# A change to a kernel

A Trainium2 kernel in Tile. Each change is traced through the code before it is run; then its result is given, and at the end why.

## The inputs

From the reference program:

~~~python
kernel_name = 'mk_gnn_resnorm_d1_gnn_r8_e7dcf2'
_drawn_inputs = setup_inputs
def setup_inputs(seed: int=0):
    np.random.seed(seed)
    _w = jnp.asarray
    def _rec_inputs():
        import jax
        import jax.numpy as jnp
        _gk = jax.random.key(seed)
        x = -0.0008691 + 1 * jax.random.normal(jax.random.fold_in(_gk, 1), (12500, 128), jnp.float32)
        src = jax.random.randint(jax.random.fold_in(_gk, 2), (400000,), 0, 12500, jnp.int32)
        dst = jax.random.randint(jax.random.fold_in(_gk, 3), (400000,), 0, 12500, jnp.int32)
        _o = jnp.argsort(dst, stable=True)
        src = src[_o]
        dst = dst[_o]
        edge_type_2 = jax.random.randint(jax.random.fold_in(_gk, 12), (400000,), 0, 2, jnp.int32)
        return (x, src, dst, edge_type_2)
    x, src, dst, edge_type_2 = _rec_inputs()
    def _L0_gnn_setup():
        import jax, jax.numpy as jnp
        import numpy as np
        IN_DIM = 128
        OUT_DIM = 128
        N_NODES = 1250
        N_EDGES = 80000
        key = jax.random.key(seed)
        ks = jax.random.split(key, 9)
        X = jax.random.normal(ks[0], (N_NODES, IN_DIM), dtype=jnp.float32)
        edge_index = jax.random.randint(ks[1], (2, N_EDGES), 0, N_NODES, dtype=jnp.int64)
        edge_types = jax.random.randint(ks[2], (N_EDGES,), 0, 2, dtype=jnp.int64)
        s = 1.0 / np.sqrt(IN_DIM)
        W_data = jax.random.uniform(ks[3], (OUT_DIM, IN_DIM), minval=-s, maxval=s, dtype=jnp.float32)
        b_data = jax.random.uniform(ks[4], (OUT_DIM,), minval=-s, maxval=s, dtype=jnp.float32)
        W_control = jax.random.uniform(ks[5], (OUT_DIM, IN_DIM), minval=-s, maxval=s, dtype=jnp.float32)
        b_control = jax.random.uniform(ks[6], (OUT_DIM,), minval=-s, maxval=s, dtype=jnp.float32)
        W_self = jax.random.uniform(ks[7], (OUT_DIM, IN_DIM), minval=-s, maxval=s, dtype=jnp.float32)
        b_self = jax.random.uniform(ks[8], (OUT_DIM,), minval=-s, maxval=s, dtype=jnp.float32)
        return {'X': X, 'edge_index': edge_index, 'edge_types': edge_types, 'W_data': W_data, 'b_data': b_data, 'W_control': W_control, 'b_control': b_control, 'W_self': W_self, 'b_self': b_self}
    _L0_gnn_all = _L0_gnn_setup()
    _L0_gnn_in = {k: v for k, v in _L0_gnn_all.items() if k in ('W_data', 'b_data', 'W_control', 'b_control', 'W_self', 'b_self')}
    del _L0_gnn_all
    return {'x': x, 'src': src, 'dst': dst, 'edge_type_2': edge_type_2, 'L0_gnn_W_data': _L0_gnn_in['W_data'], 'L0_gnn_b_data': _L0_gnn_in['b_data'], 'L0_gnn_W_control': _L0_gnn_in['W_control'], 'L0_gnn_b_control': _L0_gnn_in['b_control'], 'L0_gnn_W_self': _L0_gnn_in['W_self'], 'L0_gnn_b_self': _L0_gnn_in['b_self']}
def setup_inputs(seed=0):
    import zlib
    import numpy as np
    out = dict(_drawn_inputs(seed))
    spreads = {}
    factors = {'L0_gnn_b_self': 3.344}
    for name, (base, spread) in spreads.items():
        noise = np.random.default_rng([zlib.crc32(name.encode()), seed]).standard_normal(out[name].shape)
        drawn = base * np.exp(spread * noise) if base else spread * noise
        out[name] = jnp.asarray(drawn.astype(out[name].dtype))
    for name, factor in factors.items():
        out[name] = (out[name] * factor).astype(out[name].dtype)
    return out
~~~

## The kernel

This version passes the check below. Parts that the changes do not touch are left out, as marked.

~~~python
from contextlib import ExitStack
import concourse.bass as bass
import concourse.tile as tile
from concourse import mybir
from concourse._compat import with_exitstack
from concourse.masks import make_identity
FP = mybir.dt.float32
BF = mybir.dt.bfloat16
I32 = mybir.dt.int32
AF = mybir.ActivationFunctionType
OP = mybir.AluOpType
AX = mybir.AxisListType
PSUM = bass.MemoryType.PSUM
DRAM = bass.MemoryType.DRAM
P = 128
D = 128
N = 12500
E = 400000
NC = E // P
GC = 125
NG = NC // GC
GN = P * GC * N // E
PC = (12, 11, 11, 11)
PB = 12
EC = 20
# ... lines 26 to 31 stand in the diff
EW = 88
AW = PW + DPC * (PB - 1)
WMAX = max(AW, EW)
M0 = 50
R = 640
CAP = 32
NBLK = -(-N // P)
NQ = 25
NCELL = 4 * NQ
OVF = 64
TOP = 7
SB = 4
ACC_ROWS = 99 * P
EPS = 1e-5
assert sum(PC) + NE * EC == GC and NC % GC == 0 and NBLK == NCELL - 2 and max(PC) == PB
@with_exitstack
def kernel_body(
    ctx: ExitStack,
    tc: tile.TileContext,
    x: bass.AP,
    src: bass.AP,
    dst: bass.AP,
    etype: bass.AP,
# ... lines 55 to 61 left out
):
    nc = tc.nc
    const = ctx.enter_context(tc.tile_pool(name="const", bufs=1))
# ... lines 65 to 68 left out
    wT = const.tile([P, 3, D], FP, name="wT")
    brow = const.tile([1, 3, D], FP, name="brow")
    bad = const.tile([1, 1], I32, name="bad")
    with ExitStack() as sx:
        short_path(sx, tc, const, ident, eps, wT, brow, bad, x, src, dst, etype,
                   (w_data, w_ctrl, w_self), (b_data, b_ctrl, b_self), out)
    off = nc.values_load(bad[0:1, 0:1], min_val=0, max_val=1)
    with tc.If(off > 0):
        with ExitStack() as sx:
            long_path(sx, tc, ident, eps, wT, brow, x, src, dst, etype, out)
def finish_rows(nc, fp, h, rows, k, eps, dest):
    st = fp.tile([P, 2, 6], FP, name="st")
    mv = fp.tile([P, 2, 2], FP, name="mv")
# ... lines 82 to 84 left out
    sd = fp.tile([P, 2], FP, name="sd")
    nc.scalar.activation(sd[:rows, :k], mv[:rows, :k, 1], AF.Sqrt, bias=eps[:rows])
    rs = fp.tile([P, 2], FP, name="rs")
    nc.vector.reciprocal(rs[:rows, :k], sd[:rows, :k])
    nm = fp.tile([P, 2], FP, name="nm")
    nc.vector.scalar_tensor_tensor(nm[:rows, :k], mv[:rows, :k, 0], -1.0, rs[:rows, :k], op0=OP.mult, op1=OP.mult)
    o = fp.tile([P, 2, D], FP, name="o")
# ... lines 92 to 96 left out
def merged(*streams):
    for _, _, u in sorted(((at, k, u) for k, us in enumerate(streams) for at, u in us), key=lambda t: t[:2]):
        u()
def evenly(units, a=0.0, b=1.0):
    return [(a + (b - a) * (k + 0.5) / len(units), u) for k, u in enumerate(units)]
def short_path(ctx, tc, const, ident, eps, wT, brow, bad, x, src, dst, etype, ws, bs, out):
    nc = tc.nc
    keep = ctx.enter_context(tc.tile_pool(name="keep", bufs=1))
    dram = ctx.enter_context(tc.tile_pool(name="dram", bufs=1, space=DRAM))
    scr = ctx.enter_context(tc.tile_pool(name="scr", bufs=3, space=DRAM))
    ld = ctx.enter_context(tc.tile_pool(name="ld", bufs=2))
    pre = ctx.enter_context(tc.tile_pool(name="pre", bufs=2))
    big = ctx.enter_context(tc.tile_pool(name="big", bufs=1))
    two = ctx.enter_context(tc.tile_pool(name="two", bufs=2))
    ps1 = ctx.enter_context(tc.tile_pool(name="ps1", bufs=1, space=PSUM))
    ps2 = ctx.enter_context(tc.tile_pool(name="ps2", bufs=2, space=PSUM))
    psg = ctx.enter_context(tc.tile_pool(name="psg", bufs=2, space=PSUM))
    def windows(g):
        c = g * GC
        for i, n in enumerate(PC):
            yield "p", i, c, n
            yield "e", i, c + n, EC
# ... lines 119 to 131 stand in the diff
            nc.sync.dma_start(
# ... lines 133 to 152 stand in the diff
    nc.vector.memset(bias, 0.0)
    for i, (w, b) in enumerate(zip(ws, bs)):
        nc.scalar.dma_start(out=wn[:, i, :], in_=w)
        row = b.rearrange("(o d) -> o d", o=1)
        nc.scalar.dma_start(out=brow[:, i, :], in_=row)
        for at in range(0, P, CAP) if i < 2 else ():
            nc.scalar.dma_start(out=bias[at:at + 1, i, :], in_=row)
        if i == 2:
            nc.scalar.dma_start(out=bias[1:2, 0, :], in_=row)
    def iota(shape, pattern, base, mult, name):
        t = tmp.tile([P] + shape, I32, name=name)
        nc.gpsimd.iota(t, pattern=pattern, base=base, channel_multiplier=mult)
        return t
    def table(n, base, name):
        t = keep.tile([P, n], BF, name=name)
        nc.vector.tensor_copy(t, iota([n], [[1, n]], base, 0, f"{name}_i"))
        return t
    cell_col = keep.tile([P, NCELL], BF, name="cell_col")
# ... lines 171 to 176 left out
    ident_b = keep.tile([P, P], BF, name="ident_b")
    nc.vector.tensor_copy(ident_b, ident)
    lane_f = keep.tile([P, 1], FP, name="lane_f")
    nc.vector.tensor_copy(lane_f, iota([1], [[0, 1]], 0, 1, "i3"))
    zero = keep.tile([P, 1], FP, name="zero")
    nc.vector.memset(zero, 0.0)
    start1 = keep.tile([P, 1], FP, name="start1")
    nc.vector.tensor_single_scalar(start1, lane_f, 1.0, op=OP.is_equal)
    tri = keep.tile([P, EC, EC], BF, name="tri")
    nc.vector.tensor_scalar(tri, iota([EC, EC], [[1, EC], [-1, EC]], 0, 0, "i4"), 0.0, None, op0=OP.is_gt)
    slot_col = keep.tile([P, TOP, OVF], BF, name="slot_col")
    nc.vector.tensor_copy(slot_col, iota([TOP, OVF], [[-1, TOP], [1, OVF]], 0, 0, "i5"))
    ltri = keep.tile([P, 4, P], BF, name="ltri")
    free, own = iota([4, P], [[P // 4, 4], [1, P]], 0, 0, "i6"), iota([4], [[P // 4, 4]], 0, 1, "i7")
    own_f = tmp.tile([P, 4], FP, name="own_f")
# ... lines 192 to 195 left out
        nc.vector.tensor_scalar(ltri[:, a, :], free[:, a, :], own_f[:, a:a + 1], None, op0=OP.is_gt)
    one_col = keep.tile([P, P], BF, name="one_col")
    nc.vector.memset(one_col, 0.0)
    nc.vector.memset(one_col[:, 0:1], 1.0)
    scale = keep.tile([1, 2, P], BF, name="scale")
    nc.vector.memset(scale[:, 0, :], 128.0)
    nc.vector.memset(scale[:, 1, :], 1.0)
    worst = keep.tile([P, 3, P], FP, name="worst")
# ... lines 204 to 209 stand in the diff
    halves_b = tmp.tile([1, 2, NG * NWIN], BF, name="halves_b")
    nc.vector.tensor_copy(halves_b, halves)
    fin0 = ps1.tile([P, 512], FP, name="fin")
    for i in range(2):
        nc.tensor.matmul(fin0[:, :NG * NWIN], scale[:, i, :], halves_b[:, i, :], start=(i == 0), stop=(i == 1))
    node0 = keep.tile([P, NG, NWIN], FP, name="node0")
    nc.vector.tensor_copy(node0, fin0[:, :NG * NWIN].rearrange("p (g w) -> p g w", w=NWIN))
    near = keep.tile([rows_p, NG], FP, name="near")
    from_i = tmp.tile([rows_p, 1], I32, name="from_i")
    from_f = tmp.tile([rows_p, 1], FP, name="from_f")
    nc.gpsimd.iota(from_i, pattern=[[0, 1]], base=-PAD, channel_multiplier=DPC)
    nc.vector.tensor_copy(from_f, from_i)
    for k in range(1, NE):
        ge = raw[f"ge{k}"] = tmp.tile([rows_p, 1], FP, name=f"ge{k}")
        nc.vector.tensor_scalar(
            ge, from_f, float(DPC * PB * k - PAD), float(-DPC * PB), op0=OP.is_ge, op1=OP.mult
        )
    for k in range(1, NE):
        nc.vector.tensor_add(from_f, from_f, raw.pop(f"ge{k}"))
    nc.vector.tensor_scalar(near, near_i, from_f, None, op0=OP.add)
    place = tmp.tile([1, 2, NG, NWIN], FP, name="place")
# ... lines 231 to 238 stand in the diff
    nc.vector.tensor_reduce(worst[0:1, 2, 0:1], place[:, 0].rearrange("o g w -> o (g w)"), AX.X, OP.max)
    wps = ps1.tile([P, 512], FP, name="fin")
    for i in range(3):
        nc.tensor.transpose(wps[:, i * D:(i + 1) * D], wn[:, i, :], ident)
    nc.scalar.copy(wT, wps[:, :3 * D].rearrange("p (i d) -> p i d", d=D))
    codes = {}
    def code_of(rel, typ, width, k, kind):
        rows, n = rel.shape
        w = worst[:rows, k, :n]
        nc.vector.scalar_tensor_tensor(w, rel, float(1 - width), w, op0=OP.add, op1=OP.max)
        nc.vector.scalar_tensor_tensor(w, rel, -1.0, w, op0=OP.mult, op1=OP.max)
        second = pre.tile([rows, n], FP, name=f"{kind}sec")
        nc.vector.tensor_scalar(second, typ, 0.0, float(width), op0=OP.not_equal, op1=OP.mult)
        code = pre.tile([rows, n], FP, name=f"{kind}code")
# ... lines 253 to 259 stand in the diff
        s, d, t = raw.pop(("p", g))
        n = rows_p
        sf = pre.tile([n, P], FP, name="psf")
        rel = pre.tile([n, P], FP, name="prel")
        def first():
            nc.vector.tensor_copy(sf, s)
            nc.vector.tensor_scalar(rel, d, near[:, g:g + 1], None, op0=OP.subtract)
            codes["n", g] = code_of(rel, t, PW, 0, "p")
        def then():
# ... lines 269 to 280 stand in the diff
            cs = slice(i * EC, (i + 1) * EC)
            nc.vector.tensor_scalar(rel[:, cs], d[:, cs], node0[:, g, 2 * i + 1:2 * i + 2], None, op0=OP.subtract)
        code = code_of(rel, t, EW, 1, "e")
        parts = pre.tile([P, 2, n], I32, name="parts")
        nc.vector.tensor_single_scalar(parts[:, 0, :], s, 7, op=OP.logical_shift_right)
        nc.vector.tensor_single_scalar(parts[:, 1, :], s, 127, op=OP.bitwise_and)
        blk = pre.tile([P, n], BF, name="blk")
        nc.scalar.copy(blk, parts[:, 0, :])
# ... lines 289 to 331 stand in the diff
        shape = [rows, n, width // 2, 2]
        nc.vector.tensor_tensor(
            sel.rearrange("p n (w t) -> p n w t", t=2),
            col[:rows].rearrange("p (o w t) -> p o w t", o=1, t=2).to_broadcast(shape),
            code2.rearrange("p n (o t) -> p n o t", o=1).to_broadcast(shape),
            op=OP.is_equal,
        )
        return sel
    def give_slots(w):
        g, i = divmod(w, NE)
        blk, blk2, node2, code2, pk = (t[:, i * EC:(i + 1) * EC] for t in codes["e", g])
        s = {}
        def block_matrix():
            O = two.tile([P, EC * NCELL + P - NCELL], BF, name="O")
            nc.vector.memset(O[:, EC * NCELL:], 0.0)
            s["held"] = O
            s["O"] = O[:, :EC * NCELL].rearrange("p (c j) -> p c j", j=NCELL)
            select(s["O"], cell_col, blk2)
        def same_lane():
            eq = big.tile([P, EC, EC], BF, name="eq")
            shape = [P, EC, EC // 2, 2]
            nc.vector.tensor_tensor(
                eq.rearrange("p a (b t) -> p a b t", t=2),
                blk2.rearrange("p a (o t) -> p a o t", o=1).to_broadcast(shape),
                blk.rearrange("p (o b t) -> p o b t", o=1, t=2).to_broadcast(shape),
# ... lines 357 to 359 left out
            s["lane"] = two.tile([P, EC], FP, name="lane")
            nc.vector.tensor_reduce(s["lane"], eq, AX.X, OP.add)
        def before():
            rk = s["rk"] = ps1.tile([P, 512], FP, name="rk")
            cols = rk[:, :CQ * NCELL].rearrange("p (c j) -> p c j", j=NCELL)
            for a in range(4):
                cells = slice(a * NQ, (a + 1) * NQ)
                for j in range(0, EC, CQ):
                    nc.tensor.matmul(
                        cols[:, :, cells], ltri[:, a, :], s["O"][:, j:j + CQ, cells],
                        start=(a == 0 and j == 0), stop=(j == EC - CQ), skip_group_check=True,
                    )
        def ranks():
            ahead = two.tile([P, NCELL], BF, name="ahead")
            with nc.allow_low_precision(reason="whole numbers; those over 256 need not be exact"):
                nc.vector.tensor_reduce(
                    ahead, s["rk"][:, :CQ * NCELL].rearrange("p (c j) -> p j c", j=NCELL), AX.X, OP.add
                )
            prod = big.tile([P, EC, NCELL], BF, name="prod")
            nc.vector.tensor_tensor(
                prod, s["O"], ahead.rearrange("p (o j) -> p o j", o=1).to_broadcast([P, EC, NCELL]), op=OP.mult
            )
            h = NCELL // 2
            half = big.tile([P, EC, h], BF, name="half")
            nc.vector.tensor_add(half, prod[:, :, :h], prod[:, :, h:])
            nc.vector.tensor_add(half[:, :, :h - 26], half[:, :, :h - 26], half[:, :, 26:])
            found = two.tile([P, EC], FP, name="found")
            nc.vector.tensor_reduce(found, half[:, :, :26], AX.X, OP.add)
            rank = s["rank"] = two.tile([P, EC, 2], BF, name="rank")
            for t in range(2):
                nc.vector.tensor_add(rank[:, :, t], found, s["lane"])
        def over():
            key = two.tile([P, EC], FP, name="key")
# ... lines 393 to 395 left out
            full = two.tile([P, 8], FP, name="full")
# ... lines 397 to 399 left out
            top_i = two.tile([P, 8], I32, name="top_i")
            nc.vector.tensor_copy(top_i, top)
            bits = two.tile([P, 3, 8], I32, name="bits")
# ... lines 403 to 407 left out
            s["bits"] = two.tile([P, 3, 8], BF, name="bits_b")
            nc.scalar.copy(s["bits"], bits)
        def rank_matrix():
            rm = select(big.tile([P, EC, CAP], BF, name="rm"), rank_col, s["rank"])
            rv = s["rv"] = two.tile([P, EC, 2, CAP], BF, name="rv")
            shape = [P, EC, CAP // 2, 2]
            for v, val in enumerate((node2, code2)):
                nc.vector.tensor_tensor(
                    rv[:, :, v, :].rearrange("p c (r t) -> p c r t", t=2),
                    rm.rearrange("p c (r t) -> p c r t", t=2),
                    val.rearrange("p c (o t) -> p c o t", o=1).to_broadcast(shape),
                    op=OP.mult,
                )
        def over_before():
            nc.tensor.matmul(s["rk"][:, 500:501], ltri[:, 0, :], over_n[:, w:w + 1], start=True, stop=True)
        def over_matrix():
            om = s["om"] = two.tile([P, TOP, OVF], BF, name="om", bufs=1)
            nc.vector.tensor_scalar(om, slot_col, s["rk"][:, 500:501], None, op0=OP.is_equal)
        def put():
            for c in range(EC):
                nc.tensor.matmul(
                    s["rk"][:, :2 * CAP], s["held"][:, c * NCELL:c * NCELL + P], s["rv"][:, c].rearrange("p v r -> p (v r)"),
                    start=(c == 0), stop=(c == EC - 1), skip_group_check=True,
                )
        def spread():
            cell = s["cell"] = two.tile([P, 2 * CAP], BF, name="cell")
            nc.scalar.copy(cell, s["rk"][:, :2 * CAP])
            there = scr.tile([NCELL, CAP], BF, name="there")
            nc.sync.dma_start(out=there[:, :], in_=cell[:NCELL, :CAP])
            pick = s["pick"] = two.tile([P, NCELL, CAP], BF, name="pick")
            nc.sync.dma_start(
                out=pick.rearrange("p j r -> p (j r)"),
                in_=there.rearrange("(o j) r -> o (j r)", o=1).to_broadcast([P, NCELL * CAP]),
            )
        def turn_codes():
# ... lines 443 to 452 left out
        def keep_codes():
            rk = s["rk"]
            code = s["code"] = two.tile([P, NQ, 2], BF, name="code")
            for rows, q, at in ((P, slice(0, NQ), slice(100, 100 + NQ)), (OVF, slice(NQ - 1, NQ), slice(506, 507))):
                to = code[:rows, q]
                nc.scalar.copy(to, rk[:rows, at].rearrange("p (n o) -> p n o", o=1).to_broadcast(list(to.shape)))
            part = two.tile([OVF, 2], FP, name="part")
            nc.scalar.copy(part, rk[:OVF, 504:506])
# ... lines 461 to 476 stand in the diff
    def cells_of(ps, width, k):
        return ps[:, k * 2 * width:(k + 1) * 2 * width]
    def add_rows(out, msg, sel, start, stop):
        for j in range(3):
# ... lines 481 to 495 stand in the diff
        added.append(nc.vector.tensor_add(win, win, ps[:, :4 * wide].rearrange("p (a w) -> p a w", w=wide)[:, :, :width]))
    def gathered(g, i):
        n = PC[i]
        s = {}
        def choose():
            sel = sp.tile([P, n, 2 * PW], BF, name="psel")
            s["sel"] = select(sel, near_col, codes["p", g][1][:, i * PB:i * PB + n])
        def chunk(c):
            if c % SB == 0:
                s["msg"] = mp.tile([P, SB, 3 * D], BF, name="msg")
                for k in range(min(SB, n - c)):
                    nc.gpsimd.indirect_dma_start(
                        out=s["msg"][:, k, :], out_offset=None, in_=rows3[:, :],
                        in_offset=bass.IndirectOffsetOnAxis(
                            ap=codes["p", g][0][:, i * PB + c + k:i * PB + c + k + 1], axis=0
                        ),
                    )
            if c == 0:
                s["ps"] = sums()
                choose()
            sel = s["sel"][:, c].rearrange("p (t w) -> p t w", t=2)
            rows, cnt = (
                cells_of(s["ps"], AW, k).rearrange("p (t w) -> p t w", t=2)[:, :, DPC * c:DPC * c + PW] for k in range(2)
            )
            add_rows(rows, s["msg"][:, c % SB, :], sel, c == 0, c == n - 1)
            nc.tensor.matmul(cnt, one_col, sel, start=False, stop=(c == n - 1), skip_group_check=True)
            if c == n - 1:
                accumulate(g, 2 * i, s["ps"], AW, PW + DPC * (n - 1))
        return evenly([lambda c=c: chunk(c) for c in range(n)])
    def picked(w, tiled):
        g, i = divmod(w, NE)
        s = {"sel": {}, "msg": {}}
        per, pair = 4, 2
        def choose(q0, n=8):
            sel = select(sp.tile([P, n, 2 * EW], BF, name=f"esel{n}"), code_col, slots[w]["code"][:, q0:q0 + n])
            for k in range(n):
                s["sel"][q0 + k] = sel[:, k]
        def pick(ps, q, a0=0):
            for a in range(a0, 4):
                nc.tensor.matmul(
                    ps[CAP * a:CAP * (a + 1), :], slots[w]["pick"][:, a * NQ + q, :],
                    x3[:, 4 * q + a - a0].rearrange("p j d -> p (j d)"), start=True, stop=True, skip_group_check=True,
                )
        def rows(q):
            ps = psg.tile([P, pair, 512], FP, name="got")
            msg = two.tile([P, pair, 3 * D], BF, name="emsg", bufs=5)
            for k in range(pair):
                pick(ps[:, k, :3 * D], q + k)
                s["msg"][q + k] = msg[:, k, :]
            nc.scalar.copy(msg, ps[:, :, :3 * D])
        def last_rows():
            q = NQ - 1
            ps = psg.tile([P, pair, 512], FP, name="got")
            msg = s["msg"][q] = two.tile([P, 3 * D], BF, name="last")
            pick(ps[:, 0, :3 * D], q, 2)
            nc.scalar.copy(msg[OVF:, :], ps[OVF:, 0, :3 * D])
            nc.gpsimd.indirect_dma_start(
                out=msg[:OVF, :], out_offset=None, in_=rows3[:, :],
                in_offset=bass.IndirectOffsetOnAxis(ap=slots[w]["idx"], axis=0),
            )
        def count(q):
            if q == 0:
                s["ps"] = sums()
            nc.tensor.matmul(
                cells_of(s["ps"], EW, 1)[CAP * (q % 4):CAP * (q % 4 + 1), :], one_col[:, :CAP], s["sel"][q],
                start=(q < 4), stop=(q + 4 >= NQ), skip_group_check=True,
            )
        def unit(t):
            if t < turns:
                for q in range(t * per, (t + 1) * per, pair):
                    rows(q)
            if t == 0:
                choose(0)
            if t == 1:
                choose(8)
            if t == 3:
                choose(16)
                choose(24, 1)
            if 0 < t < turns:
                for q in range((t - 1) * per, t * per if t < turns - 1 else NQ):
                    count(q)
            for u in tiled.get(t, []):
                u()
            if t == turns - 1:
                last_rows()
            if t > 0:
                for q in range((t - 1) * per, t * per if t < turns else NQ):
                    add_rows(cells_of(s["ps"], EW, 0), s["msg"].pop(q), s["sel"][q], False, q == NQ - 1)
            if t == turns:
# ... lines 585 to 609 stand in the diff
            ps = ps1.tile([P, 512], FP, name="fin")
            s["xT"] = fp.tile([P, 512], FP, name="xT", bufs=1)
            for i, (_, _, rows) in enumerate(tiles):
                nc.tensor.transpose(ps[:, i * P:i * P + rows], s["xs"][:rows, i, :], ident[:rows, :rows])
            for i, (_, _, rows) in enumerate(tiles):
                nc.scalar.copy(s["xT"][:, i * P:i * P + rows], ps[:, i * P:i * P + rows])
        def product(i):
            if i == 0:
                s["ph"] = ps1.tile([P, 512], FP, name="fin")
            _, c, rows = tiles[i]
            terms = [(s["xT"][:, i * P:i * P + rows], wT[:, 2, :])]
            terms += [(acc[g][:, t, c:c + rows], wT[:, t, :]) for t in range(2)]
            terms += [(acc[g][:, 2 + t, c:c + rows], bias[:, t, :]) for t in range(2)]
            for j, (left, right) in enumerate(terms):
                nc.tensor.matmul(
                    s["ph"][:rows, i * D:(i + 1) * D], left, right, start=(j == 0), stop=(j == len(terms) - 1)
                )
        def norm():
            h = s["h"] = fp.tile([P, 4, D], FP, name="h")
            st = fp.tile([P, 4, 6], FP, name="st")
            mv = s["mv"] = fp.tile([P, 4, 2], FP, name="mv")
            for i, (_, _, rows) in enumerate(tiles):
# ... lines 632 to 644 stand in the diff
            nc.vector.reciprocal(rs[:rows, :k], sd[:rows, :k])
            nm = fp.tile([P, 4], FP, name="nm")
            nc.vector.scalar_tensor_tensor(
                nm[:rows, :k], mv[:rows, :k, 0], -1.0, rs[:rows, :k], op0=OP.mult, op1=OP.mult
            )
            for i, (n, _, r) in enumerate(tiles):
                nc.scalar.activation(
                    h[:r, i, :], h[:r, i, :], AF.Identity, bias=nm[:r, i:i + 1], scale=rs[:r, i:i + 1]
                )
                nc.sync.dma_start(out=out[n:n + r, :], in_=h[:r, i, :])
        return [begin, turn] + [lambda i=i: product(i) for i in range(k)] + [norm, write]
    pairs = NG * NE
    begun = {}
# ... lines 658 to 694 stand in the diff
    nc.vector.tensor_reduce(far[:, :3], worst, AX.X, OP.max)
    nc.vector.tensor_reduce(far[:, 3:4], over_n, AX.X, OP.max)
    nc.vector.tensor_scalar(far[:, 3:4], far[:, 3:4], float(TOP), None, op0=OP.subtract)
    pf = ps1.tile([P, 512], FP, name="fin")
    nc.tensor.matmul(pf[:, :pairs], one_col, over_n, start=True, stop=True)
    nc.vector.tensor_reduce(far[:, 4:5], pf[:, :pairs], AX.X, OP.max)
    nc.vector.tensor_scalar(far[:, 4:5], far[:, 4:5], float(OVF), None, op0=OP.subtract)
    nc.vector.tensor_single_scalar(far, far, 0.0, op=OP.is_gt)
    nc.tensor.transpose(pf[:5, 128:128 + P], far, ident)
    most4 = keep.tile([5, 1], FP, name="most4")
    nc.vector.tensor_reduce(most4, pf[:5, 128:128 + P], AX.X, OP.max)
    nc.tensor.transpose(pf[:1, 256:261], most4, ident[:5, :5])
    one_i = keep.tile([1, 1], FP, name="one_i")
    nc.vector.tensor_reduce(one_i, pf[:1, 256:261], AX.X, OP.max)
    nc.vector.tensor_copy(bad, one_i)
def long_path(ctx, tc, ident, eps, wT, brow, x, src, dst, etype, out):
    nc = tc.nc
    dram = ctx.enter_context(tc.tile_pool(name="dram", bufs=1, space=DRAM))
    lc = ctx.enter_context(tc.tile_pool(name="lconst", bufs=1))
    lw = ctx.enter_context(tc.tile_pool(name="lwork", bufs=3))
    lps = ctx.enter_context(tc.tile_pool(name="lps", bufs=1, space=PSUM))
    blocks = [(t, min(2, N // P - t), P) for t in range(0, N // P, 2)] + [(N // P, 1, N % P)]
    table = dram.tile([2 * N, D], FP, name="table")
    acc = dram.tile([ACC_ROWS, D], FP, name="acc")
    zeros = lc.tile([P, 33 * D], FP, name="zeros")
    nc.vector.memset(zeros, 0.0)
    acc_z = acc.rearrange("(p r) d -> p (r d)", p=P)
    for i in range(3):
        nc.sync.dma_start(out=acc_z[:, i * 33 * D:(i + 1) * 33 * D], in_=zeros)
    ones = lc.tile([1, P], FP, name="lones")
    nc.vector.memset(ones, 1.0)
    before = lc.tile([P, P], FP, name="before")
    nc.vector.memset(before, 1.0)
    nc.gpsimd.affine_select(
        out=before, in_=before, pattern=[[-1, P]], compare_op=OP.is_gt, fill=0.0, base=0, channel_multiplier=1
    )
    spare_i = lc.tile([P, 1], I32, name="spare_i")
    nc.gpsimd.iota(spare_i, pattern=[[0, 1]], base=N, channel_multiplier=1)
    spare = lc.tile([P, 1], FP, name="spare")
    nc.vector.tensor_copy(spare, spare_i)
    def rows_T(t, k, rows):
        xt = lw.tile([P, 2, D], FP, name="lx")
        n0, nn = t * P, (k - 1) * P + rows
        nc.scalar.dma_start(out=xt[:rows, :k, :], in_=x[n0:n0 + nn, :].rearrange("(k p) d -> p k d", p=rows))
        pT = lps.tile([P, 2, P], FP, name="lpT")
        for i in range(k):
            nc.tensor.transpose(pT[:, i, :rows], xt[:rows, i, :], ident[:rows, :rows])
        xT = lw.tile([P, 2, P], FP, name="lxT")
        nc.scalar.copy(xT[:, :k, :rows], pT[:, :k, :rows])
        return xt, xT
    table2 = table.rearrange("(n t) d -> n (t d)", t=2)
    for t, k, rows in blocks:
        n0, nn = t * P, (k - 1) * P + rows
        _, xT = rows_T(t, k, rows)
        y = lw.tile([P, 2, 2 * D], FP, name="y")
        for i in range(k):
            pY = lps.tile([P, 2 * D], FP, name="pY")
            nc.tensor.matmul(pY[:rows, :], xT[:, i, :rows], wT[:, 0:2, :], start=True, stop=False)
            nc.tensor.matmul(pY[:rows, :], ones[:, :rows], brow[:, 0:2, :], start=False, stop=True)
            nc.scalar.copy(y[:rows, i, :], pY[:rows, :])
# ... lines 755 to 760 left out
    with tc.For_i(0, NC, 1) as c:
# ... lines 762 to 771 left out
        msg = lw.tile([P, D], FP, name="lmsg")
# ... lines 773 to 783 left out
        to = lw.tile([P, 1], I32, name="to")
        nc.vector.tensor_scalar(to, dup, away, d_f, op0=OP.mult, op1=OP.add)
        pm = lps.tile([P, D], FP, name="pm")
        nc.tensor.matmul(pm, same, msg, start=True, stop=True)
# ... lines 788 to 795 left out
    for t, k, rows in blocks:
        n0, nn = t * P, (k - 1) * P + rows
        at = lambda a: a[n0:n0 + nn, :].rearrange("(k p) d -> p k d", p=rows)
        xt, xT = rows_T(t, k, rows)
# ... lines 800 to 815 left out
def kernel(**inputs):
# ... lines 817 to 821 left out
    for name in _INS:
        a = _np.ascontiguousarray(inputs[name])
        arrays[f"in_{name}_dram"] = a
        args.append(
            nc.dram_tensor(f"in_{name}_dram", a.shape, mybir.dt.from_np(a.dtype), kind="ExternalInput").ap()
        )
    args.append(nc.dram_tensor("out_0_dram", (N, D), FP, kind="ExternalOutput").ap())
# ... lines 829 to 832 left out
~~~

## The check

Each version is built for the chip and then run in the instruction-level simulator with its race detector on. The run must end, and the outputs must be finite and agree with the reference within bounds. A version can fail by a data race, a semaphore race, a deadlock, NaN or inf, wrong values, a read of memory that it has not written, or a refusal by the build. The simulator fills memory that was never written with NaN and refuses most reads of bytes that still belong to an earlier tile. Tile gives a tile its slot at its first write; tiles of one tag take their slots in the order in which the code first writes them, while other ready work may be reordered; a deadlock over slots is found when the kernel is built.

## Change 1, to the kernel above

~~~diff
--- before.py
+++ after.py
@@ -26,6 +26,7 @@
 CQ = 4
 NE = len(PC)
 NWIN = 2 * NE
+LAG = 2
 DPC = P * N // E
 PAD = 10
 PW = DPC + 2 * PAD
@@ -119,13 +120,40 @@
             c += n + EC
     def edges(a, c, n):
         return a[c * P:(c + n) * P].rearrange("(p c) -> p c", c=n)
+    rows_p = NE * PB
+    raw = {}
+    starts = {k: [c for kind, _, c, _ in windows(0) if kind == k] for k in "pe"}
+    assert all(b - a == 31 for k in "pe" for a, b in zip(starts[k][k == "p":], starts[k][1 + (k == "p"):]))
+    def load(g, kind):
+        names = ("src", "dst", "typ")
+        if kind == "e":
+            raw[kind, g] = [ld.tile([P, NE, EC], I32, name=f"e{name}") for name in names]
+            c = g * GC + starts["e"][0]
+            for t, a in zip(raw[kind, g], (src, dst, etype)):
+                at = a[c * P:(c + 31 * (NE - 1)) * P].rearrange("(i k) -> i k", k=31 * P)[:, :EC * P]
+                nc.sync.dma_start(out=t[:, :NE - 1, :], in_=at.rearrange("i (p c) -> p i c", c=EC))
+                nc.sync.dma_start(out=t[:, NE - 1, :], in_=edges(a, c + 31 * (NE - 1), EC))
+        else:
+            raw[kind, g] = [ld.tile([rows_p, P], I32, name=f"p{name}") for name in names]
+            c = g * GC
+            for t, a in zip(raw[kind, g], (src, dst, etype)):
+                nc.sync.dma_start(out=t[:PB, :], in_=a[c * P:(c + PB) * P].rearrange("(c p) -> c p", p=P))
+                for i in range(1, NE):
+                    b = c + starts["p"][i]
+                    nc.sync.dma_start(
+                        out=t[i * PB:(i + 1) * PB, :], in_=a[b * P:(b + PB) * P].rearrange("(c p) -> c p", p=P)
+                    )
     first_i = keep.tile([1, NG, NWIN], I32, name="first_i")
-    for i, (_, _, c, _) in enumerate(windows(0)):
-        nc.sync.dma_start(
-            out=first_i[:, :, i:i + 1],
-            in_=dst.rearrange("(o g e) -> o g e", o=1, g=NG)[:, :, c * P:c * P + 1],
-        )
-    rows_p = NE * PB
+    def load_first(kind):
+        for i, (k, _, c, _) in enumerate(windows(0)):
+            if k == kind:
+                nc.sync.dma_start(
+                    out=first_i[:, :, i:i + 1],
+                    in_=dst.rearrange("(o g e) -> o g e", o=1, g=NG)[:, :, c * P:c * P + 1],
+                )
+    load_first("e")
+    load(0, "e")
+    load_first("p")
     near_i = keep.tile([rows_p, NG], I32, name="near_i")
     for kind, i, c, _ in windows(0):
         if kind == "p":
@@ -133,20 +161,44 @@
                 out=near_i[i * PB:(i + 1) * PB, :],
                 in_=dst.rearrange("(o g e) -> o g e", o=1, g=NG)[:, :, c * P].to_broadcast([PB, NG]),
             )
-    raw = {}
-    def load(g):
-        raw["p", g] = [ld.tile([rows_p, P], I32, name=f"p{name}") for name in ("src", "dst", "typ")]
-        raw["e", g] = [ld.tile([P, NE * EC], I32, name=f"e{name}") for name in ("src", "dst", "typ")]
-        for kind, i, c, n in windows(g):
-            for t, a in zip(raw[kind, g], (src, dst, etype)):
-                if kind == "p":
-                    nc.sync.dma_start(
-                        out=t[i * PB:(i + 1) * PB, :], in_=a[c * P:(c + PB) * P].rearrange("(c p) -> c p", p=P)
-                    )
-                else:
-                    nc.sync.dma_start(out=t[:, i * EC:(i + 1) * EC], in_=edges(a, c, n))
-    load(0)
-    early = ExitStack()
+    load(0, "p")
+    early, pro = ExitStack(), ExitStack()
+    x3 = keep.tile([P, NBLK, 3, D], BF, name="x3")
+    rows3 = dram.tile([N, 3 * D], BF, name="rows3")
+    step = 14
+    def split_x(pool):
+        tiles, units = {}, []
+        pieces = [(b, min(step, NBLK - b), P) for b in range(0, NBLK, step)]
+        b, m, _ = pieces.pop()
+        pieces += [(b, m - 1, P), (b + m - 1, 1, N - (NBLK - 1) * P)]
+        def at(t, b, m, rows):
+            return t[b * P:b * P + (m - 1) * P + rows, :].rearrange("(k p) d -> p k d", p=rows)
+        def fetch(b, m, rows):
+            t = tiles[b] = pool.tile([P, step, D], FP, name="xt")[:rows, :m, :]
+            nc.scalar.dma_start(out=t, in_=at(x, b, m, rows))
+        def split(b, m, rows):
+            t = tiles.pop(b)
+            h, mm, lo = (x3[:rows, b:b + m, j, :] for j in range(3))
+            nc.scalar.copy(h, t)
+            nc.vector.tensor_sub(t, t, h)
+            nc.scalar.copy(mm, t)
+            nc.vector.tensor_sub(lo, t, mm)
+        def store():
+            for b, m, rows in pieces:
+                nc.sync.dma_start(
+                    out=at(rows3, b, m, rows), in_=x3[:rows, b:b + m].rearrange("p k j d -> p k (j d)")
+                )
+        ahead = 4
+        for p in pieces[:ahead]:
+            fetch(*p)
+        for k, p in enumerate(pieces):
+            def unit(k=k, p=p):
+                split(*p)
+                if k + ahead < len(pieces):
+                    fetch(*pieces[k + ahead])
+            units.append(unit)
+        return units, store
+    split_units, store_rows = split_x(pro.enter_context(tc.tile_pool(name="pro", bufs=4)))
     tmp = early.enter_context(tc.tile_pool(name="tmp", bufs=1))
     wn = tmp.tile([P, 3, D], FP, name="wn")
     bias = keep.tile([P, 2, D], FP, name="bias")
@@ -204,6 +256,7 @@
     nc.vector.memset(worst, 0.0)
     over_n = keep.tile([P, NG * NE], BF, name="over_n")
     halves = tmp.tile([1, 2, NG * NWIN], I32, name="halves")
+    nc.vector.memset(x3[:, NBLK - 1], 0.0)
     first = first_i.rearrange("o g w -> o (g w)")
     nc.vector.tensor_single_scalar(halves[:, 0, :], first, 7, op=OP.logical_shift_right)
     nc.vector.tensor_single_scalar(halves[:, 1, :], first, 127, op=OP.bitwise_and)
@@ -231,8 +284,12 @@
     ref = tmp.tile([1, NG, NE, 2], I32, name="ref")
     nc.gpsimd.iota(ref, pattern=[[GN, NG], [0, NE], [-PAD, 2]], base=PAD - M0, channel_multiplier=0)
     ref = ref.rearrange("o g e k -> o g (e k)")
+    least = tmp.tile([1, NG, NWIN], FP, name="least")
+    for i, (_, _, c, _) in enumerate(windows(0)):
+        nc.vector.memset(least[:, :, i:i + 1], float(max(0, c * DPC - PAD)))
     nc.vector.tensor_tensor(place[:, 0], first_i, ref, op=OP.subtract)
-    nc.vector.tensor_scalar(place[:, 1], place[:, 0], 0.0, float(R - WMAX), op0=OP.max, op1=OP.min)
+    nc.vector.tensor_tensor(place[:, 1], place[:, 0], least, op=OP.max)
+    nc.vector.tensor_scalar(place[:, 1], place[:, 1], float(R - WMAX), None, op0=OP.min)
     place_i = keep.tile([1, NG, NWIN], I32, name="place_i")
     nc.vector.tensor_copy(place_i, place[:, 1])
     nc.vector.tensor_tensor(place[:, 0], place[:, 0], place[:, 1], op=OP.not_equal)
@@ -253,7 +310,7 @@
         nc.vector.scalar_tensor_tensor(code, rel, 1.0 if kind == "e" else 0.0, second, op0=OP.add, op1=OP.add)
         return code
     def twice(name, t):
-        t2 = pre.tile(list(t.shape) + [2], BF, name=name)
+        t2 = pre.tile(list(t.shape) + [2], BF, name=name, bufs=3)
         nc.scalar.copy(t2, t.rearrange("p (n o) -> p n o", o=1).to_broadcast(list(t2.shape)))
         return t2
     def prep_p(g):
@@ -269,12 +326,12 @@
             ps = ps1.tile([P, 512], FP, name="fin")
             nc.tensor.transpose(ps[:, :n], sf, ident[:n, :n])
             nc.tensor.transpose(ps[:, 128:128 + n], codes.pop(("n", g)), ident[:n, :n])
-            idx = pre.tile([P, n], I32, name="pidx")
+            idx = pre.tile([P, n], I32, name="pidx", bufs=3)
             nc.scalar.copy(idx, ps[:, :n])
             codes["p", g] = (idx, twice("pcol2", ps[:, 128:128 + n]))
         return [first, then]
     def prep_e(g):
-        s, d, t = raw.pop(("e", g))
+        s, d, t = (a.rearrange("p i c -> p (i c)") for a in raw.pop(("e", g)))
         n = NE * EC
         rel = pre.tile([P, n], FP, name="erel")
         for i in range(NE):
@@ -289,43 +346,6 @@
         pk = pre.tile([P, n], FP, name="pk")
         nc.vector.scalar_tensor_tensor(pk, s, 256.0, code, op0=OP.mult, op1=OP.add)
         codes["e", g] = (blk, twice("blk2", parts[:, 0, :]), twice("node2", parts[:, 1, :]), twice("code2", code), pk)
-    prep_e(0)
-    for u in prep_p(0):
-        u()
-    x3 = keep.tile([P, NBLK, 3, D], BF, name="x3")
-    rows3 = dram.tile([N, 3 * D], BF, name="rows3")
-    nc.vector.memset(x3[:, NBLK - 1], 0.0)
-    with tc.tile_pool(name="pro", bufs=2) as pro:
-        step = 14
-        for b0 in range(0, NBLK, step):
-            k = min(step, NBLK - b0)
-            pieces = [(0, k, P)]
-            if b0 + k == NBLK:
-                pieces = [(0, k - 1, P), (k - 1, 1, N - (NBLK - 1) * P)]
-            xt = pro.tile([P, step, D], FP, name="xt")
-            rest = pro.tile([P, step, D], FP, name="rest", bufs=1)
-            for i, m, rows in pieces:
-                at = (b0 + i) * P
-                nc.scalar.dma_start(
-                    out=xt[:rows, i:i + m, :],
-                    in_=x[at:at + (m - 1) * P + rows, :].rearrange("(k p) d -> p k d", p=rows),
-                )
-            for i, m, rows in pieces:
-                a, r = xt[:rows, i:i + m, :], rest[:rows, i:i + m, :]
-                h, mm, lo = (x3[:rows, b0 + i:b0 + i + m, j, :] for j in range(3))
-                nc.scalar.copy(h, a)
-                nc.vector.tensor_sub(r, a, h)
-                nc.scalar.copy(mm, r)
-                nc.vector.tensor_sub(lo, r, mm)
-                at = (b0 + i) * P
-                nc.sync.dma_start(
-                    out=rows3[at:at + (m - 1) * P + rows, :].rearrange("(k p) d -> p k d", p=rows),
-                    in_=x3[:rows, b0 + i:b0 + i + m].rearrange("p k j d -> p k (j d)"),
-                )
-    early.close()
-    mp = ctx.enter_context(tc.tile_pool(name="msg", bufs=6))
-    sp = ctx.enter_context(tc.tile_pool(name="sel", bufs=2))
-    fp = ctx.enter_context(tc.tile_pool(name="fin", bufs=2))
     slots = {}
     def select(sel, col, code2):
         rows, n, width = sel.shape
@@ -461,16 +481,16 @@
             idx = two.tile([OVF, 1], I32, name="idx")
             nc.vector.scalar_tensor_tensor(idx, part[:, 0:1], 128.0, part[:, 1:2], op0=OP.mult, op1=OP.add)
             s["idx"] = idx
-        s["tiled"] = {4: [put, spread], 5: [turn_codes, keep_codes]}
+        s["tiled"] = {4: [put, spread, over_before], 6: [turn_codes, keep_codes]}
         return s, [(0.58, block_matrix), (0.66, same_lane)], [
-            (0.02, before), (0.16, ranks), (0.26, over), (0.3, rank_matrix), (0.38, over_before), (0.5, over_matrix),
+            (0.1, before), (0.2, ranks), (0.3, rank_matrix), (0.4, over), (0.75, over_matrix),
         ]
     def pick_matrix(w):
         def half(a, b):
             t = slots[w]["pick"][:, a:b].rearrange("p j r -> p (j r)")
             nc.vector.tensor_scalar(t, t, lane_f, None, op0=OP.is_equal)
         h = NCELL // 2
-        return [(0.45 + a / 1000, lambda a=a: half(a, a + h)) for a in range(0, NCELL, h)]
+        return [(0.6 + a / 1000, lambda a=a: half(a, a + h)) for a in range(0, NCELL, h)]
     acc, added = {}, []
     def sums():
         return ps2.tile([P, 512], FP, name="sums")
@@ -481,15 +501,24 @@
             nc.tensor.matmul(
                 out, msg[:, j * D:(j + 1) * D], sel, start=(start and j == 0), stop=stop, skip_group_check=True
             )
-    def accumulate(g, i, ps, wide, width):
+    lap = R - GN
+    def begin_acc(g):
         if g not in acc:
             acc[g] = fp.tile([P, 4, R], FP, name="acc")
-            lap = R - GN
-            for k, start in ((slice(0, 2), zero), (slice(2, 3), start1), (slice(3, 4), zero)):
-                clear = acc[g][:, k, lap if g else 0:]
-                nc.scalar.copy(clear, start.rearrange("p (o c) -> p o c", o=1).to_broadcast(list(clear.shape)))
-            if g:
-                nc.scalar.copy(acc[g][:, :, :lap], acc[g - 1][:, :, GN:])
+            at = lap if g else 0
+            for cells, start in (
+                (acc[g][:, 0:2, :], zero), (acc[g][:, 2, at:], start1), (acc[g][:, 3, :], zero), (acc[g][:, 2, :at], zero)
+            ):
+                if cells.shape[-1]:
+                    shape = list(cells.shape)
+                    start = start.rearrange("p (o c) -> p o c", o=1) if len(shape) == 3 else start
+                    nc.scalar.copy(cells, start.to_broadcast(shape))
+    def pass_on(g):
+        if g + 1 < NG:
+            begin_acc(g + 1)
+            added.append(nc.vector.tensor_add(acc[g + 1][:, :, :lap], acc[g + 1][:, :, :lap], acc[g][:, :, GN:]))
+    def accumulate(g, i, ps, wide, width):
+        begin_acc(g)
         with tc.issue_after(added[-2].ins) if len(added) > 1 else ExitStack():
             at = nc.vector.value_load(place_i[0:1, g, i:i + 1], min_val=0, max_val=R - WMAX)
         win = acc[g][:, :, bass.ds(at, width)]
@@ -585,25 +614,25 @@
                 accumulate(g, 2 * i + 1, s["ps"], EW, EW)
         turns = (NQ - 1) // per
         return evenly([lambda t=t: unit(t) for t in range(turns + 1)])
-    def finish(g):
-        n0 = g * GN - M0
-        tiles = [(n0 + c, c, P - 3) for c in range(0, GN, P - 3)]
-        if g == 0:
-            tiles[0] = (0, M0, P - 3 - M0)
-        batches = [tiles]
-        if g == NG - 1:
-            batches.append([(N - M0, GN, M0)])
-        units = []
-        for tl in batches:
-            units += finish_batch(g, tl)
-        return units
+    soon = {NE - 2: (0, 1), NE - 1: (2, 3, 4)}
+    assert (starts["p"][NE - 1]) * DPC - PAD >= 2 * (P - 3)
+    def finish(g, ks):
+        full = P - 3
+        tiles = []
+        for k in ks:
+            a, b = min(k * full, GN), min(k * full + full, GN + M0)
+            a = M0 if g == 0 and k == 0 else a
+            tiles.append((g * GN - M0 + a, a, b - a))
+        return finish_batch(g, tiles)
     def finish_batch(g, tiles):
         s = {}
-        k, full = len(tiles), P - 3
+        k = len(tiles)
+        full = max(t[2] for t in tiles)
         def begin():
             s["xs"] = fp.tile([P, 4, D], FP, name="xs")
-            if tiles[0][2] < full and k > 1:
-                nc.vector.memset(s["xs"][:, 0, :], 1.0)
+            for i, (_, _, rows) in enumerate(tiles):
+                if rows < full:
+                    nc.vector.memset(s["xs"][:, i, :], 1.0)
             for i, (n, _, rows) in enumerate(tiles):
                 nc.sync.dma_start(out=s["xs"][:rows, i, :], in_=x[n:n + rows, :])
         def turn():
@@ -632,13 +661,13 @@
                 nc.vector.scalar_tensor_tensor(
                     h[:rows, i, :], s["ph"][:rows, i * D:(i + 1) * D], 0.0, s["xs"][:rows, i, :], op0=OP.max, op1=OP.add
                 )
-                if rows < full and k > 1:
+                if rows < full:
                     nc.vector.memset(mv[:, i, :], 1.0)
                 nc.vector.bn_stats(st[:rows, i, :], h[:rows, i, :])
                 nc.vector.bn_aggr(mv[:rows, i, :], st[:rows, i, :])
         def write():
             h, mv = s["h"], s["mv"]
-            rows = tiles[-1][2]
+            rows = full
             sd = fp.tile([P, 4], FP, name="sd")
             nc.scalar.activation(sd[:rows, :k], mv[:rows, :k, 1], AF.Sqrt, bias=eps[:rows])
             rs = fp.tile([P, 4], FP, name="rs")
@@ -658,37 +687,62 @@
     def begin_slots(w):
         slots[w], a, b = give_slots(w)
         begun[w] = b
-        return a
-    for w in range(3):
-        merged(begin_slots(w))
-        if w < 2:
-            merged(begun.pop(w))
-            for t in sorted(slots[w]["tiled"]):
-                for u in slots[w]["tiled"][t]:
-                    u()
+        return [u for _, u in a]
+    def all_slots(w):
+        units = begin_slots(w) + [u for _, u in begun.pop(w)]
+        return units + [u for t in sorted(slots[w]["tiled"]) for u in slots[w]["tiled"][t]]
+    prep_e(0)
+    merged(evenly(all_slots(0) + all_slots(1)), evenly(split_units))
+    load(1, "e")
+    load(1, "p")
+    early.close()
+    pro.close()
+    mp = ctx.enter_context(tc.tile_pool(name="msg", bufs=6))
+    sp = ctx.enter_context(tc.tile_pool(name="sel", bufs=2))
+    fp = ctx.enter_context(tc.tile_pool(name="fin", bufs=2))
     merged(pick_matrix(0))
-    load(1)
-    rest = []
+    for u in begin_slots(2):
+        u()
+    store_rows()
+    for u in prep_p(0):
+        u()
+    chunks, closed, rest = {}, {}, []
+    for p in range(pairs):
+        g, i = divmod(p, NE)
+        for c, (_, u) in enumerate(gathered(g, i)):
+            at = LAG + (p + (c + 0.5) / PC[i]) * (pairs - LAG) / pairs
+            chunks.setdefault(int(at), []).append((at % 1, u))
+        closed.setdefault(int(at), []).append(p)
     for w in range(pairs):
         g, i = divmod(w, NE)
         more = []
-        if i == 0 and g + 1 < NG:
+        if i == 1 and g + 1 < NG:
             more.append((0.1, lambda: prep_e(g + 1)))
-        if i == 1 and g + 1 < NG:
+        if i == 2 and g + 1 < NG:
             more += evenly(prep_p(g + 1), 0.1, 0.7)
-            if g + 2 < NG:
-                load(g + 2)
+        if i == 3 and g + 2 < NG:
+            load(g + 2, "e")
+            load(g + 2, "p")
         if w + 3 < pairs:
-            more += [(0.55, lambda: merged(begin_slots(w + 3)))]
+            more += [(0.55, lambda: [u() for u in begin_slots(w + 3)])]
         merged(
-            gathered(g, i),
+            chunks.pop(w, []),
             picked(w, slots[w + 2]["tiled"] if w + 2 < pairs else {}),
             begun.pop(w + 2) if w + 2 < pairs else [],
             pick_matrix(w + 1) if w + 1 < pairs else [],
             more,
             evenly(rest),
         )
-        rest = finish(g) if i == NE - 1 else []
+        slots.pop(w)
+        rest = []
+        for p in closed.pop(w, []):
+            gp, ip = divmod(p, NE)
+            if ip == NE - 1:
+                rest.append(lambda gp=gp: pass_on(gp))
+                if gp < NG - 1:
+                    rest += finish(gp, range(4))
+            if gp == NG - 1 and ip in soon:
+                rest += finish(gp, soon[ip])
     for u in rest:
         u()
     far = keep.tile([P, 5], FP, name="far")
~~~

### Trace

1. The hunks in order.
   - Constant `LAG = 2`.
   - `load` is split by kind. Edge tiles become `[P, NE, EC]`, with two DMAs each. `load_first` is split as well.
   - `split_x` holds the x split: pool `pro` with bufs=4, in-place subtraction, stores to `rows3` put off.
   - The memset of `x3[:, NBLK-1]` moves earlier.
   - `least` gives window-specific lower clamps for `place`.
   - `twice` and `pidx` take bufs=3.
   - The inline prologue is removed.
   - `tiled` becomes `{4: [put, spread, over_before], 6: [turn_codes, keep_codes]}`, and `over_before` leaves the timed list. `pick_matrix` moves to 0.6.
   - `begin_acc` and `pass_on` replace the copy of the lap.
   - `finish` takes tile numbers, with `soon` for the last group. Padding memsets follow `full`.
   - The driver is rebuilt with `all_slots`, lagged `chunks` and `closed`.

2. Loads. DPC=4, GN=500, NG=25 and pairs=100. The windows start at p: 0, 32, 63, 94 and e: 12, 43, 74, 105. The differences tested by the assertion are 31 for e (43-12, 74-43, 105-74) and for p (63-32, 94-63), so it holds. For g=24 the strided view starts at chunk 3012 and ends at 3105. The last block is 3105..3125, and NC=3125. The p loads reach 3000+94+12=3106. All are in bounds, and each edge tile is filled by three blocks plus one.

3. Does `ld` with bufs=2 jam? Loads 0 and 1 take both slots. `load(2, ...)` comes at w=3, after `prep_e(0)`, `prep_p(0)`, `prep_e(1)` at w=1 and `prep_p(1)` at w=2. The slots of group 0 are free by then. In the middle, g=12: `load(14)` at w=51 needs group 12's slots, which were read by w=46. That closes.

4. The x split. Pieces are 14 blocks at 0, 14, ..., 70. The last step `pieces.pop()` is (84, 14) and becomes (84, 13, 128) and (97, 1, 84). Four fetches precede the units, and unit k fetches piece k+4 only after splitting k, so four slots suffice. `nc.vector.tensor_sub(t, t, h)` is elementwise at identical addresses. The rows 84..127 of block 97 get their zeros from `nc.vector.memset(x3[:, NBLK - 1], 0.0)`, written before the split. `store_rows()` follows all splits and precedes every gather from `rows3`. This order is sound.

5. Pool order: `pro` is entered before `tmp`, and `early.close()` precedes `pro.close()`, so the nesting is last in, first out. `halves`, `least` and `place`, all from `tmp`, are used before the close.

6. `least`: a p window at c expects place near 4c+40 and is now clamped at 4c-10; for e3 the clamp is 410 against R-WMAX=552. Its six siblings are written column by column before the max. The tile is `[1, NG, NWIN]`, all eight columns covered. Legal on VectorE.

7. `begin_acc(0)`: at=0, so `acc[g][:, 2, :at]` is empty and skipped by `if cells.shape[-1]`. For g=1 the plane 2 is split at 140 and all bytes are written. `pass_on(g)` adds 140 columns into the next tile before `finish(g+1, ...)` reads it.

8. Last group: chunk positions are 2+0.98(p+f). Pair 99 ends at 2+0.98*(99+10.5/11)=99.95, so every chunk lands in w<100. `soon` for ip=2 finishes columns below 250, while pair 3's p window starts at or above 94*4-10=366 and its e window at or above 410. Nothing adds to those columns later.

9. Codes under the lag: `prep_p(g+1)` at w=4g+2 takes the slot of group g-2 with bufs=3, and that group's last chunk is near w=2+0.98*(4g-4), earlier. `prep_e(g+1)` at position 0.1 of w=4g+1 precedes `begin_slots(4g+4)` at 0.55. Both close.

10. `rk` in the steady loop. For window w+2: `before` at 0.1 writes columns 0..399; `ranks` reads them at 0.2; `over` at 0.4 writes `over_n[:, w:w+1]`. Unit t=4 lies at 4.5/7=0.643 and runs put, spread, `over_before`, so column 500 is written there. `over_matrix` at 0.75 reads `s["rk"][:, 500:501]`, and t=6 lies at 0.929. Writer before reader. The `start=True` of `over_before` clears the bank's bits, not its data, as the Trainium skill states under PSUM, and `put` and `spread` have finished by then in code order.

11. Does the prologue keep that order for windows 0 and 1? The line is `units = begin_slots(w) + [u for _, u in begun.pop(w)]`, followed by `return units + [u for t in sorted(slots[w]["tiled"]) for u in slots[w]["tiled"][t]]`. The resulting list for w=0 is: block_matrix, same_lane, before, ranks, rank_matrix, over, **over_matrix**, put, spread, **over_before**, turn_codes, keep_codes. The fractions 0.75 and 0.643 are dropped here, and the timed list runs whole before the tiled one. `evenly` preserves the list order and `merged` only interleaves `split_units`, so nothing moves `over_before` ahead.

12. What do the bytes hold? `s["rk"] = ps1.tile([P, 512], FP, name="rk")` is a fresh tile. Before `over_matrix` its only writer is `before`, into `rk[:, :CQ * NCELL]`, columns 0..399. `ranks` reads the same 400. Column 500 of window 0's tile has no writer yet, and `tensor_scalar(om, slot_col, s["rk"][:, 500:501], ...)` reads it as the per-partition scalar. With `fin` a separate tag, nothing printed has written that bank's column 500: it is memory never written. The tracker cannot order the read behind a write that comes later in the code; it makes the later `over_before` wait for the read instead.

13. Window 1: tag `rk` has bufs=1, so the tile reuses the same bank. Column 500 still holds window 0's `over_before` result and belongs to the earlier tile when window 1's `over_matrix` reads it. That is refused as well. Before the change, `over_before` at 0.38 stood ahead of `over_matrix` at 0.5 in the merged list for both windows.

14. Could the fault be harmless? Were the NaN let through, `is_equal` would give an all-zero `om` and window 0's overflow edges would lose their slots. With 2560 edges over about 98 blocks the mean is 26 against CAP=32, so overflow is common and values would be wrong. On no path does this read become valid.

15. Weighing: loads, clamps, accumulator hand-over and lagged chunks close. The prologue read of `rk[:, 500:501]` ahead of its writer happens in the first window on every schedule. The forecast is a failure through a read of unwritten PSUM, repeated in window 1 as a read of an earlier tile's bytes; NaN or wrong values would be the later consequence if the read were admitted.

Verdict before the run: it reads memory that it has not written, or goes out of bounds (chance of passing: 4 in 100).

### Result

The version read memory that it had not written, or went out of bounds.

~~~text
RuntimeError: Attempt to read data for psum tensor rk_316 (id: 3) accessed memory that's uninitialized
~~~

## Trying a fix

Step 11 found this fault. The uninitialized psum tensor `rk_316` is likely window 0's `rk` tile, whose column 500 `over_matrix` reads before `over_before` writes it. The message names no column. `all_slots` must keep the main loop's order for windows 0 and 1.

~~~diff
--- before.py
+++ after.py
@@ -690,6 +690,7 @@
         return [u for _, u in a]
     def all_slots(w):
-        units = begin_slots(w) + [u for _, u in begun.pop(w)]
-        return units + [u for t in sorted(slots[w]["tiled"]) for u in slots[w]["tiled"][t]]
+        units = begin_slots(w)
+        timed = begun.pop(w) + [((t + 0.5) / 7, u) for t, us in slots[w]["tiled"].items() for u in us]
+        return units + [u for _, u in sorted(timed, key=lambda t: t[0])]
     prep_e(0)
     merged(evenly(all_slots(0) + all_slots(1)), evenly(split_units))
~~~

Sorting puts `put`, `spread` and `over_before` at 0.643, `over_matrix` at 0.75 and `turn_codes`, `keep_codes` at 0.929, as in the main loop. The sort is stable, so units of one turn keep their order. No tile or byte is added. The remaining risk is a second fault hidden by the early stop, in the lagged chunks or the accumulator hand-over; the slot counts recounted there close, so a pass is likely. Chance of passing: 82 in 100.

The patched version passed the check.

The pass confirms that placing `over_before` ahead of `over_matrix` in windows 0 and 1 is enough for the check, and that no second fault stops the patched version there. It settles nothing about a chip. The patch cures the fault: the sorted positions 0.643, 0.75 and 0.929 are those of the main loop, and `tiled`, the lagged chunks and the accumulator hand-over stay as the change set them.

## Why change 1 failed

The read of `rk[:, 500:501]` needs an earlier write in the code, since here Tile orders this read only behind a write of those bytes that is already traced; the message and the code order bear this out. Before the change, `over_before` at 0.38 and `over_matrix` at 0.5 shared one timed list.

A chip would be harmed too (not run): the Trainium skill's PSUM page says that nothing resets PSUM data within a process, so `om` would be built from a leftover scalar.

The trace in hindsight. The forecast was right, by the real cause. Step 11 decided it by writing out the prologue's list, and step 12 by bounding what `before` writes at column 399. Step 6 is false in "Its six siblings are written column by column": `least` has eight columns, so the e3 column has seven siblings.

The message settles that a read of unwritten bytes in an `rk` tile is refused, and the patched version's pass, with only the prologue's order changed, ties it to `over_matrix`. Step 13's refusal in window 1 and step 14's wrong values were not run. The patched version has neither fault, since `over_before` comes first in both windows. Its pass also bears out, for the checker, the places closed in steps 2 to 9.

To carry over. When a unit moves between two lists that one driver merges by position and another runs one after the other, write out the order under each driver and check that every producer, here `over_before`, still precedes its reader.
